# Re-ordering of the software-pipelined graph-attention step across the PE, ACT, DVE and Pool streams, with the gate product split in two

A Trainium2 kernel in raw Bass, reviewed for correctness before it was run.

## The reference

~~~python
import numpy as np
import jax
import jax.numpy as jnp
def _softmax(x, axis=-1):
    return jax.nn.softmax(x, axis=axis)
def _gelu(x):
    return jax.nn.gelu(x, approximate=True)
def _silu(x):
    return jax.nn.silu(x)
def _sigmoid(x):
    return jax.nn.sigmoid(x)
def _layernorm(x, axis=-1, eps=1e-05):
    m = jnp.mean(x, axis=axis, keepdims=True)
    v = jnp.var(x, axis=axis, keepdims=True)
    return (x - m) / jnp.sqrt(v + eps)
def _scatter_add(tgt, idx, src, axis=0):
    return tgt.at[idx].add(src)
def _segment_sum(src, seg, n):
    return jax.ops.segment_sum(src, seg, n)
kernel_name = 'mk_adj_resnorm_d2_adj_r2_78f50d'
def setup_inputs(seed: int=0):
    np.random.seed(seed)
    _w = jnp.asarray
    def _rec_inputs():
        import jax
        import jax.numpy as jnp
        _gk = jax.random.key(seed)
        x = -0.0002928 + 1 * jax.random.normal(jax.random.fold_in(_gk, 1), (16, 512, 256), jnp.float32)
        _w = (1.0 + jnp.arange(512, dtype=jnp.float32)) ** (-0.5)
        _w = _w / _w.mean()
        _pij = jnp.clip(0.03125 * _w[:, None] * _w[None, :], 0.0, 1.0)
        _a = jax.random.uniform(jax.random.fold_in(_gk, 2), (16, 512, 512)) < _pij
        adj = _a.astype(jnp.int32)
        return (x, adj)
    x, adj = _rec_inputs()
    def _L0_gnn_setup():
        import jax, jax.numpy as jnp
        import numpy as np
        ALPHA = 0.2
        def _leaky(x):
            return jnp.where(x >= 0, x, ALPHA * x)
        key = jax.random.key(seed)
        k1, k2, k3, k4 = jax.random.split(key, 4)
        B, N, F_in, F_out = (4, 1024, 256, 256)
        h = jax.random.normal(k1, (B, N, F_in), dtype=jnp.float32)
        W = jax.random.normal(k2, (F_in, F_out), dtype=jnp.float32) * 0.05
        a = jax.random.normal(k3, (2 * F_out, 1), dtype=jnp.float32) * 0.05
        adj = jax.random.randint(k4, (B, N, N), 0, 2, dtype=jnp.int32)
        return {'h': h, 'W': W, 'a': a, 'adj': adj}
    _L0_gnn_all = _L0_gnn_setup()
    _L0_gnn_in = {k: v for k, v in _L0_gnn_all.items() if k in ('W', 'a')}
    del _L0_gnn_all
    def _L1_gnn_setup():
        import jax, jax.numpy as jnp
        import numpy as np
        B, N, H, NH = (8, 512, 256, 8)
        DK = H // NH
        key = jax.random.key(seed)
        ks = jax.random.split(key, 6)
        x = jax.random.normal(ks[0], (B, N, H), dtype=jnp.float32)
        adj = jax.random.randint(ks[1], (B, N, N), 0, 2, dtype=jnp.int32)
        adj = jnp.maximum(adj, jnp.eye(N, dtype=jnp.int32)[None])
        s = 1.0 / np.sqrt(H)
        Wq = jax.random.normal(ks[2], (H, H), dtype=jnp.float32) * s
        Wk = jax.random.normal(ks[3], (H, H), dtype=jnp.float32) * s
        Wv = jax.random.normal(ks[4], (H, H), dtype=jnp.float32) * s
        Wg = jax.random.normal(ks[5], (H, 2 * H), dtype=jnp.float32) * (1.0 / np.sqrt(2 * H))
        bg = jnp.zeros((H,), dtype=jnp.float32)
        return {'x': x, 'adj': adj, 'Wq': Wq, 'Wk': Wk, 'Wv': Wv, 'Wg': Wg, 'bg': bg}
    _L1_gnn_all = _L1_gnn_setup()
    _L1_gnn_in = {k: v for k, v in _L1_gnn_all.items() if k in ('Wq', 'Wk', 'Wv', 'Wg', 'bg')}
    del _L1_gnn_all
    return {'x': x, 'adj': adj, 'L0_gnn_W': _L0_gnn_in['W'], 'L0_gnn_a': _L0_gnn_in['a'], 'L1_gnn_Wq': _L1_gnn_in['Wq'], 'L1_gnn_Wk': _L1_gnn_in['Wk'], 'L1_gnn_Wv': _L1_gnn_in['Wv'], 'L1_gnn_Wg': _L1_gnn_in['Wg'], 'L1_gnn_bg': _L1_gnn_in['bg']}
def reference(x, adj, L0_gnn_W, L0_gnn_a, L1_gnn_Wq, L1_gnn_Wk, L1_gnn_Wv, L1_gnn_Wg, L1_gnn_bg):
    import jax
    import jax.numpy as jnp
    def _L0_gnn_ref(h, W, a, adj):
        import jax, jax.numpy as jnp
        import numpy as np
        ALPHA = 0.2
        def _leaky(x):
            return jnp.where(x >= 0, x, ALPHA * x)
        F_out = W.shape[1]
        Wh = jnp.matmul(h, W)
        Wh_sg = jax.lax.stop_gradient(Wh)
        a1 = a[:F_out, 0]
        a2 = a[F_out:, 0]
        s_i = Wh_sg @ a1
        s_j = Wh_sg @ a2
        e = _leaky(s_i[:, :, None] + s_j[:, None, :])
        e = jnp.where(adj > 0, e, jnp.float32(-9000000000000000.0))
        attention = jax.nn.softmax(e, axis=1)
        h_prime = jnp.einsum('bij,bjf->bif', attention, Wh)
        return _leaky(h_prime)
    def _L1_gnn_ref(x, adj, Wq, Wk, Wv, Wg, bg):
        import jax, jax.numpy as jnp
        import numpy as np
        B, N, H, NH = (8, 512, 256, 8)
        DK = H // NH
        b, n, h = x.shape
        q = (x @ Wq.T).reshape(b, n, NH, DK)
        k = (x @ Wk.T).reshape(b, n, NH, DK)
        v = (x @ Wv.T).reshape(b, n, NH, DK)
        scores = jnp.einsum('bqhd,bkhd->bhqk', q, k) / jnp.sqrt(jnp.float32(DK))
        mask = (adj != 0)[:, None, :, :]
        scores = jnp.where(mask, scores, -jnp.inf)
        attn = jax.nn.softmax(scores, axis=-1)
        c = jnp.einsum('bhqk,bkhd->bqhd', attn, v).reshape(b, n, h)
        gate = jax.nn.sigmoid(jnp.concatenate([c, x], axis=2) @ Wg.T + bg)
        return gate * x + (1.0 - gate) * c
    x = _layernorm(x + _L0_gnn_ref(x, L0_gnn_W, L0_gnn_a, adj), axis=-1)
    x = _layernorm(x + _L1_gnn_ref(x, adj, L1_gnn_Wq, L1_gnn_Wk, L1_gnn_Wv, L1_gnn_Wg, L1_gnn_bg), axis=-1)
    return x
_drawn_inputs = setup_inputs
def setup_inputs(seed=0):
    import zlib
    import numpy as np
    out = dict(_drawn_inputs(seed))
    spreads = {'L1_gnn_bg': (0.0, 0.49)}
    factors = {}
    for name, (base, spread) in spreads.items():
        noise = np.random.default_rng([zlib.crc32(name.encode()), seed]).standard_normal(out[name].shape)
        drawn = base * np.exp(spread * noise) if base else spread * noise
        out[name] = jnp.asarray(drawn.astype(out[name].dtype))
    for name, factor in factors.items():
        out[name] = (out[name] * factor).astype(out[name].dtype)
    return out
~~~

## The kernel before

This version passed the check below.

Parts that the change does not touch are left out, as marked.

~~~python
from contextlib import ExitStack
import concourse.bass as bass
from concourse import mybir
ALU = mybir.AluOpType
ACT = mybir.ActivationFunctionType
F32 = mybir.dt.float32
F32R = mybir.dt.float32r
BF16 = mybir.dt.bfloat16
I32 = mybir.dt.int32
P = 128
B, N, H, NH = 16, 512, 256, 8
DK = H // NH
NT = N // P
CT = H // P
GROUPS, GH = 2, 4
ALPHA = 0.2
EPS = 1e-5
SCALE = float(DK) ** -0.5
MASKED = -float(2 ** 53)
EMPTY = MASKED / 2
CONSTS = 2
S_TILES = GH * NT
ST_TILES = GH
class Batch:
    def __init__(self, base, i=None, steps=0):
        self.base, self.i, self.steps = base, i, steps
    def back(self, n):
        return Batch(self.base - n, self.i, self.steps) if self.i is not None or self.base >= n else None
    def count(self, per_batch, k):
        fixed = per_batch * self.base + k
        return fixed if self.i is None else self.i * (per_batch * self.steps) + fixed
class Step:
    def __init__(self, t, i=None, steps=0):
        there = [i is not None or 0 <= t - n < B for n in range(3)]
        self.f, self.b, self.c = (Batch(t - n, i, steps) if there[n] else None for n in range(3))
# ... lines 36 to 39 left out
def gnn_kernel(nc, x, adj, w0, a_row, wqT, wkT, wvT, wgT, bg, out):
    with ExitStack() as ctx:
        def sb(name, shape, dt=F32):
            return ctx.enter_context(nc.sbuf_tensor(name, shape, dt))
        def psum(name, shape):
            return ctx.enter_context(nc.psum_tensor(name, shape, F32))
        def sem(name):
            return ctx.enter_context(nc.semaphore(name))
# ... lines 48 to 210 left out
        def _(sp):
# ... lines 212 to 218 left out
            sp.dma_start(a2_row[:], a_row[1:2, :].broadcast_to([P, H])).then_inc(weights_loaded, 16)
            sp.dma_start(half_bg[:], bg).then_inc(weights_loaded, 16)
            def number(batch):
                value = batch.count(1, 0)
# ... lines 223 to 234 left out
            def step(st):
# ... lines 236 to 273 left out
                if c:
# ... lines 275 to 278 left out
                    sp.dma_start(out[bass.ds(finished, 1)].rearrange("b (t p) f -> p (b t) f", p=P),
                                 x1T.rearrange("p c (t f) -> p (c t) f", f=H)).then_inc(out_stored, 16)
            run(step, sp)
            sp.wait_ge(out_stored, 16 * B)
        @block.tensor
        def _(pe):
            def score_tiles(batch, g, first, count):
                for i in range(first, first + count):
                    s, qt, n = GH * g + i // NT, i % NT, S_TILES * g + i
# ... lines 288 to 291 left out
                    pe.matmul(s_ps[:, n % 2, :], q_stack[0:96, s, qt * P:(qt + 1) * P], k_stack[0:96, s, :],
                              start=True, stop=True).then_inc(s_ready, 1)
            def st_pair(batch, par, k):
                u = k // 2
                g, kt = u // NT, u % NT
                if k % (2 * NT) == 0:
                    pe.wait_ge(max_rows_loaded[g], batch.count(32, 32))
                for h4 in (2 * (k % 2), 2 * (k % 2) + 1):
# ... lines 300 to 303 left out
                    pe.matmul(st_ps[:, n % 2, :], k_stack[0:98, s, kt * P:(kt + 1) * P], q_stack[0:98, s, :],
                              start=False, stop=True).then_inc(st_ready, 1)
            def attend_values(batch, par, u):
                g, kt = u // NT, u % NT
                pe.wait_ge(probs_ready, batch.count(32, GH * (u + 1)))
# ... lines 309 to 320 left out
                                     start=True, stop=True, skip_group_check=True)
                last.then_inc(sums_ready, 1)
            def turn_maxima(batch, g):
                pe.wait_ge(neg_split, batch.count(2, g + 1))
                pe.transpose(misc_ps[0:2 * S_TILES, 0:P], neg_parts[:, g, :], ident[:]).then_inc(max_turned, 1)
            def turn_rows(j, src, done):
                for tt in range(NT):
                    last = pe.transpose(work_ps[:, j, tt * P:tt * P + P], src[:, tt, j * P:j * P + P], ident[:])
                last.then_inc(done, 1)
            def project_nodes(j, a_parts, w_parts, par, done, tiles=(0, 1)):
                pick = (lambda w, ct, tt: w[:, ct, tt * P:tt * P + P]) if par is None else \
                    (lambda w, ct, tt: w[:, par, ct, tt * P:tt * P + P])
                for a in tiles:
                    last = split_product(pe, work_ps[:, j, a * H:a * H + H], (a_parts, w_parts),
                                         lambda w, ct: pick(w, ct, 2 * j + a), lambda w, ct: w[:, ct, :])
                if 1 in tiles:
                    last.then_inc(done, 1)
            def project_features(j, w_parts, par, done):
                split_product(pe, work_ps[:, j, :], (w_parts, (x1_hi, x1_lo)),
                              lambda w, ct: w[:, ct, j * P:j * P + P], lambda a, ct: a[:, par, ct, :]
                              ).then_inc(done, 1)
            def turn_adj(j):
                bank = work_ps[:, j, :].bitcast(BF16)
                for a in range(2):
                    jt = 2 * j + a
                    for it in range(NT):
                        last = pe.transpose(bank[:, a * N + it * P:a * N + it * P + P],
                                            adj_code[:, it, jt * P:jt * P + P], ident_bf[:])
                last.then_inc(adjT_ready, 1)
            def attend0(it):
                for jt in range(NT):
                    last = pe.matmul(work_ps[:, it // 2, (it % 2) * H:(it % 2) * H + H],
                                     work_a[:, jt, it * P:it * P + P], wh[:, jt, :], start=(jt == 0),
                                     stop=(jt == NT - 1))
                last.then_inc(att0_ready, 1)
            def gate(par, ft):
                cols = slice(ft * P, ft * P + P)
                for ct in range(CT):
                    pe.matmul(work_ps[:, ft, :], wgc[:, ct, cols], cT[:, par, ct, :], start=(ct == 0), stop=False)
                for ct in range(CT):
                    for n, (w, xx) in enumerate(((wgx_hi, x1_hi), (wgx_lo, x1_hi), (wgx_hi, x1_lo))):
                        last = pe.matmul(work_ps[:, ft, :], w[:, ct, cols], xx[:, par, ct, :],
                                         start=False, stop=(ct == CT - 1 and n == 2))
                last.then_inc(gate_ready, 1)
            def turn_result(j):
                for a in range(2):
                    tt = 2 * j + a
                    for ct in range(CT):
                        last = pe.transpose(work_ps[:, j, a * H + ct * P:a * H + ct * P + P],
                                            diff[:, ct, tt * P:tt * P + P], ident[:])
                last.then_inc(y1_turned, 1)
            pe.wait_ge(consts_made, CONSTS)
            pe.wait_ge(weights_ready, 1)
            def step(st):
                f, b, c, par, alt = st.f, st.b, st.c, st.par, 1 - st.par
                if f:
                    pe.wait_ge(x_loaded, f.count(16, 16))
                    if f.back(3):
                        pe.wait_ge(out_ready, f.back(3).count(1, 1))
                    elif f.back(1):
                        pe.wait_ge(v_copied, f.back(1).count(2, 2))
                    turn_rows(0, x_in, xT_ready)
                    turn_rows(1, x_in, xT_ready)
                if c:
                    st_pair(c, par, 15)
                if b:
                    score_tiles(b, 0, 6, 2)
                if c:
                    attend_values(c, par, 7)
                if b:
                    score_tiles(b, 0, 8, 2)
                if b:
                    score_tiles(b, 0, 10, 2)
                w0_parts = (x_hi, x_lo), (w0_hi, w0_lo)
                if f:
                    pe.wait_ge(x_split, f.count(2, 2))
                    project_nodes(0, *w0_parts, None, wh_ready)
                if b:
                    score_tiles(b, 0, 12, 2)
                if f:
                    project_nodes(1, *w0_parts, None, wh_ready, (0,))
                if b:
                    score_tiles(b, 0, 14, 2)
                if f:
                    project_nodes(1, *w0_parts, None, wh_ready, (1,))
                    pe.wait_ge(adj_coded, f.count(1, 1))
                    pe.wait_ge(wh_copied, f.count(2, 1))
                    turn_adj(0)
                if b:
                    if c:
                        pe.wait_ge(rec_ready, c.count(2, 1))
                    else:
                        pe.wait_ge(logits_masked, b.count(4, 4))
                    turn_maxima(b, 0)
                if f:
                    pe.wait_ge(wh_copied, f.count(2, 2))
                    turn_adj(1)
                    if b:
                        pe.wait_ge(max_rows_copied, b.count(2, 1))
                    split_product(pe, misc_ps[:], ((wa1_hi, wa1_lo), (x_hi, x_lo)),
                                  lambda w, ct: w[:, ct, :], lambda a, ct: a[:, ct, :]).then_inc(s_i_ready, 1)
                if b:
                    st_pair(b, alt, 0)
                    st_pair(b, alt, 1)
                    score_tiles(b, 1, 0, 2)
                    st_pair(b, alt, 2)
                if c:
                    if f:
                        pe.wait_ge(logits_masked, f.count(4, 4))
                    elif b:
                        pe.wait_ge(max_rows_copied, b.count(2, 1))
                    else:
                        pe.wait_ge(rec_ready, c.count(2, 1))
                    row_sums(c, 1)
                if b:
                    attend_values(b, alt, 0)
                    st_pair(b, alt, 3)
                    st_pair(b, alt, 4)
                    attend_values(b, alt, 1)
                    score_tiles(b, 1, 2, 2)
                    st_pair(b, alt, 5)
                if c:
                    pe.wait_ge(c_ready, c.count(2, 2))
                    if f:
                        pe.wait_ge(masks_ready, f.count(2, 2))
                    elif c.back(1):
                        pe.wait_ge(out_ready, c.back(1).count(1, 1))
                    gate(par, 0)
                if b:
                    score_tiles(b, 1, 4, 2)
                if c:
                    gate(par, 1)
                if f:
                    pe.wait_ge(probs0_ready, f.count(4, 4))
                    pe.wait_ge(wh_scaled, f.count(1, 1))
                for it in range(NT):
                    if b:
                        score_tiles(b, 1, 6 + 2 * it, 2)
                    if f:
                        if it % 2 == 0:
                            if c:
                                pe.wait_ge(tanh_ready, c.count(2, it // 2 + 1))
                            else:
                                pe.wait_ge(masks_ready, f.count(2, it // 2 + 1))
                        attend0(it)
                if b:
                    score_tiles(b, 1, 14, 2)
                    st_pair(b, alt, 6)
                    st_pair(b, alt, 7)
                    attend_values(b, alt, 2)
                    if c:
                        pe.wait_ge(rec_ready, c.count(2, 2))
                    elif f:
                        pe.wait_ge(logits_masked, f.count(4, 4))
                    turn_maxima(b, 1)
                    attend_values(b, alt, 3)
                    st_pair(b, alt, 8)
                if f:
                    pe.wait_ge(x1_ready, f.count(1, 1))
                    for j in range(2):
                        pe.wait_ge(att0_leaky, f.count(2, j + 1))
                        turn_rows(j, y, x1T_ready)
                if b:
                    st_pair(b, alt, 9)
                if f:
                    pe.wait_ge(x1_split, f.count(2, 2))
                    project_features(0, (wq_hi, wq_lo), par, q_ready)
                    project_features(1, (wq_hi, wq_lo), par, q_ready)
                if b:
                    attend_values(b, alt, 4)
                    st_pair(b, alt, 10)
                if f:
                    for j in range(2):
# ... lines 494 to 498 left out
                if b:
                    st_pair(b, alt, 11)
                if f:
                    for j in range(2):
# ... lines 503 to 506 left out
                if c:
                    pe.wait_ge(y1T_ready, c.count(1, 1))
                    for j in range(2):
                        if f:
                            pe.wait_ge(v_copied, f.count(2, j + 1))
                        else:
                            pe.wait_ge(tanh_ready, c.count(2, j + 1))
                        turn_result(j)
                if b:
                    st_pair(b, alt, 12)
                if f:
                    score_tiles(f, 0, 0, 2)
                if b:
                    st_pair(b, alt, 13)
                if f:
                    score_tiles(f, 0, 2, 2)
                if b:
                    attend_values(b, alt, 6)
                    st_pair(b, alt, 14)
                if f:
                    score_tiles(f, 0, 4, 2)
            run(step, pe)
        @block.scalar
        def _(act):
            def exp_pair(batch, k):
                u = k // 2
                g, kt = u // NT, u % NT
                if k % 2 == 0 and (g or batch.back(1)):
                    act.wait_ge(av_done, batch.count(8, u - NT + 1))
                    if kt == NT - 1:
                        act.wait_ge(sums_ready, batch.count(2, g))
                    else:
                        act.wait_ge(probs_added, batch.count(6, 3 * (g - 1) + kt + 1))
                for h4 in (2 * (k % 2), 2 * (k % 2) + 1):
                    n = GH * u + h4
                    act.wait_ge(st_ready, batch.count(32, n + 1))
                    act.activation(probs[:, kt, h4, :], st_ps[:, n % 2, :], ACT.Exp, scale=SCALE
                                   ).then_inc(probs_ready, 1)
            def copy_group(batch, par, g):
                act.wait_ge(av_done, batch.count(8, NT * (g + 1)))
                if batch.back(2):
                    act.wait_ge(mixed, batch.back(2).count(1, 1))
                act.copy(cT[:, par, g, :], av_ps[:]).then_inc(av_copied, 1)
            def copy_max_rows(batch, g):
                act.wait_ge(max_turned, batch.count(2, g + 1))
                if batch.back(1):
                    act.wait_ge(max_rows_loaded[g], batch.back(1).count(32, 32))
                act.copy(max_rows[:, g, :], misc_ps[0:2 * S_TILES, 0:P]).then_inc(max_rows_copied, 1)
                act.wait_ge(max_rows_copied, batch.count(2, g + 1))
                if batch.back(1):
                    act.wait_ge(st_ready, batch.back(1).count(32, 16 * (g + 1)))
                for r in range(2):
                    dst = q_stack[96 + r:97 + r, GH * g:GH * g + GH, :].bitcast(F32)
                    act.dma_start(dst.rearrange("r s (t q) -> r (s t) q", q=P),
                                  max_rows[S_TILES * r:S_TILES * r + S_TILES, g, :]
                                  ).then_inc(max_rows_loaded[g], 16)
            def step(st):
                f, b, c, par, alt = st.f, st.b, st.c, st.par, 1 - st.par
                if f:
                    for j in range(2):
                        act.wait_ge(xT_ready, f.count(2, j + 1))
                        act.copy(x_hi[:, j, :], work_ps[:, j, :]).then_inc(x_hi_ready, 1)
                if c:
                    exp_pair(c, 15)
                    copy_group(c, par, 1)
                if f:
                    for j in range(2):
                        act.wait_ge(wh_ready, f.count(2, j + 1))
                        act.copy(wh[:, 2 * j:2 * j + 2, :], work_ps[:, j, :].rearrange("p (a f) -> p a f", a=2)
                                 ).then_inc(wh_copied, 1)
                if b:
                    copy_max_rows(b, 0)
                if b:
                    exp_pair(b, 0)
                    exp_pair(b, 1)
                    exp_pair(b, 2)
                    exp_pair(b, 3)
                    exp_pair(b, 4)
                    exp_pair(b, 5)
                if f:
                    act.wait_ge(z_steps, f.count(3, 3))
                    for jt in range(NT):
                        act.wait_ge(logits_leaky, f.count(4, jt + 1))
                        act.activation(work_a[:, jt, :], work_a[:, jt, :], ACT.Exp, bias=neg_max0[:, jt:jt + 1],
                                       accum_out=sum0[:, jt:jt + 1]).then_inc(probs0_ready, 1)
                if c:
                    if c.back(1):
                        act.wait_ge(y1T_ready, c.back(1).count(1, 1))
                    for j in range(2):
                        act.wait_ge(gate_ready, c.count(2, j + 1))
                        act.activation(mix[:, j, :], work_ps[:, j, :], ACT.Tanh, bias=half_bg[:, j:j + 1], scale=0.5
                                       ).then_inc(tanh_ready, 1)
                if f:
                    for j in range(2):
                        act.wait_ge(att0_ready, f.count(4, 2 * j + 2))
                        act.mul(work_b[:, j, :], work_ps[:, j, :], ALPHA).then_inc(att0_sloped, 1)
                if b:
                    exp_pair(b, 6)
                    exp_pair(b, 7)
                    copy_max_rows(b, 1)
                    exp_pair(b, 8)
                if f:
                    if c:
                        act.wait_ge(x1T_rebuilt, c.count(1, 1))
                    for j in range(2):
                        act.wait_ge(x1T_ready, f.count(2, j + 1))
                        act.copy(x1_hi[:, par, j, :], work_ps[:, j, :]).then_inc(x1_hi_ready, 1)
                if b:
                    copy_group(b, alt, 0)
                    exp_pair(b, 9)
                if f:
                    for j in range(2):
                        act.wait_ge(q_ready, f.count(2, j + 1))
                        act.copy(work_a[:, j, :].bitcast(F32R), work_ps[:, j, :]).then_inc(q_hi_ready, 1)
                if b:
                    exp_pair(b, 10)
                if f:
                    for j in range(2):
                        act.wait_ge(k_ready, f.count(2, j + 1))
                        act.copy(work_b[:, j, :].bitcast(F32R), work_ps[:, j, :]).then_inc(k_hi_ready, 1)
                if b:
                    exp_pair(b, 11)
                if f:
                    for j in range(2):
# ... lines 631 to 649 left out
        def _(dve):
            def max_tiles(batch, par, g, first, count):
                if first == 0 and batch.back(1):
                    dve.wait_ge(neg_split, batch.back(1).count(2, g + 1))
                for i in range(first, first + count):
                    qt, n = i % NT, S_TILES * g + i
# ... lines 656 to 661 left out
            def split_maxima(batch, g):
                dve.wait_ge(s_maxed, batch.count(32, 16 * (g + 1)))
                if batch.back(1):
                    dve.wait_ge(max_turned, batch.back(1).count(2, g + 1))
                hi, lo = neg_parts[:, g, 0:S_TILES], neg_parts[:, g, S_TILES:2 * S_TILES]
                dve.tensor_scalar(hi.bitcast(F32R), row_max[:, g, :], -1.0, None, ALU.mult
                                  ).then_inc(neg_hi_ready, 1)
                dve.wait_ge(neg_hi_ready, batch.count(2, g + 1))
                dve.scalar_tensor_tensor(out=lo.bitcast(F32R), in0=row_max[:, g, :], scalar=-1.0, in1=hi,
                                         op0=ALU.mult, op1=ALU.subtract).then_inc(neg_split, 1)
            def flag_rows(batch, par):
                dve.tensor_scalar(nonempty[:], row_max[:, 0, 0:NT], EMPTY, None, ALU.is_gt
# ... lines 674 to 677 left out
                if batch.back(2):
                    dve.wait_ge(rstd1f_ready, batch.back(2).count(1, 1))
                dve.tensor_tensor(row_flag[:, par, :], nonempty[:], inv_nonempty[:], ALU.mult
                                  ).then_inc(row_flag_ready, 1)
            def lo_part(j, dst, hi, done):
                dve.tensor_tensor(dst, work_ps[:, j, :], hi, ALU.subtract).then_inc(done, 1)
            def normalise_group(batch, par, g):
                if g or batch.back(1):
# ... lines 686 to 689 left out
                dve.wait_ge(av_copied, batch.count(2, g + 1))
                dve.tensor_tensor(cT[:, par, g, :], cT[:, par, g, :], rec[:], ALU.mult).then_inc(c_ready, 1)
            def code_adj(batch, par):
                dve.wait_ge(adj_loaded, batch.count(16, 16))
                dve.tensor_copy(adj_code[:], adj_in[:])
                dve.tensor_scalar(mask_q[:, par], adj_in[:], 0.0, MASKED, ALU.is_equal, ALU.mult
                                  ).then_inc(adj_coded, 1)
            def step(st):
                f, b, c, par, alt = st.f, st.b, st.c, st.par, 1 - st.par
                if st.first:
                    code_adj(f, par)
                if b:
                    max_tiles(b, alt, 0, 6, 2)
                if f:
                    for j in range(2):
                        dve.wait_ge(x_hi_ready, f.count(2, j + 1))
                        lo_part(j, x_lo[:, j, :], x_hi[:, j, :], x_split)
                if b:
                    max_tiles(b, alt, 0, 8, 8)
                    split_maxima(b, 0)
                    flag_rows(b, alt)
                if f:
                    copied = in_register(dve, f.count(2, 2))
                    dve.wait_ge(consts_made, CONSTS)
                    dve.wait_ge(wh_copied, copied)
                    for tt in range(NT):
                        last = dve.tensor_tensor_reduce(y[:, tt, :], wh[:, tt, :], a2_row[:], 1.0, 0.0, ALU.mult,
                                                        ALU.add, s_j[:, tt:tt + 1])
                    last.then_inc(s_j_ready, 1)
                    if c:
                        dve.wait_ge(st_ready, c.count(32, 32))
                    for j in range(2):
# ... lines 722 to 724 left out
                        dve.tensor_scalar(mask_k[:, par, 2 * j:2 * j + 2, :], src, 0.0, MASKED, ALU.is_equal,
                                          ALU.mult).then_inc(masks_ready, 1)
                    if b:
                        for hh in range(4):
# ... lines 729 to 732 left out
                    dve.wait_ge(consts_made, CONSTS)
                    dve.wait_ge(masks_ready, made)
                    dve.wait_ge(s_i_ready, summed)
                    for jt in range(NT):
# ... lines 737 to 740 left out
                    dve.wait_ge(s_j_ready, f.count(1, 1))
                    dve.tensor_tensor(z_max[:], max_i[:], s_j[:], ALU.add).then_inc(z_steps, 1)
                    dve.wait_ge(z_steps, f.count(3, 1))
                    dve.tensor_scalar(z_slope[:], z_max[:], -ALPHA, None, ALU.mult).then_inc(z_steps, 1)
                    dve.wait_ge(z_steps, f.count(3, 2))
                    dve.scalar_tensor_tensor(out=neg_max0[:], in0=z_max[:], scalar=-1.0, in1=z_slope[:],
                                             op0=ALU.mult, op1=ALU.min).then_inc(z_steps, 1)
                if b:
                    max_tiles(b, alt, 1, 0, 2)
# ... lines 750 to 764 left out
                for j in range(2):
                    if f:
                        dve.wait_ge(att0_sloped, f.count(2, j + 1))
                        dve.tensor_tensor(y[:, 2 * j:2 * j + 2, :].rearrange("p a f -> p (a f)"), work_ps[:, j, :],
                                          work_b[:, j, :], ALU.max).then_inc(att0_leaky, 1)
                    if b:
                        max_tiles(b, alt, 1, 12 + 2 * j, 2)
# ... lines 772 to 785 left out
                if f:
                    dve.wait_ge(rstd0_ready, f.count(1, 1))
                    for tt in range(NT):
                        last = dve.tensor_scalar(y[:, tt, :], y[:, tt, :], mv0[:, tt, 0:1], rstd0[:, tt:tt + 1],
                                                 ALU.subtract, ALU.mult)
                    last.then_inc(x1_ready, 1)
                if c:
                    dve.wait_ge(diff_ready, c.count(1, 1))
                    dve.wait_ge(tanh_ready, c.count(2, 2))
                    dve.scalar_tensor_tensor(out=mix[:], in0=mix[:], scalar=1.0, in1=diff[:], op0=ALU.add,
                                             op1=ALU.mult).then_inc(gated, 1)
                    dve.wait_ge(gated, c.count(1, 1))
                    dve.scalar_tensor_tensor(out=mix[:], in0=mix[:], scalar=0.5, in1=cT[:, par], op0=ALU.mult,
                                             op1=ALU.add).then_inc(mixed, 1)
                if f:
                    if c:
                        dve.wait_ge(x1T_rebuilt, c.count(1, 1))
                    for j in range(2):
                        dve.wait_ge(x1_hi_ready, f.count(2, j + 1))
                        lo_part(j, x1_lo[:, par, j, :], x1_hi[:, par, j, :], x1_split)
                if st.next:
                    code_adj(st.next, alt)
                if f:
                    for j in range(2):
                        dve.wait_ge(q_hi_ready, f.count(2, j + 1))
                        lo_part(j, work_a[:, 2 + j, :].bitcast(F32R), work_a[:, j, :], q_split)
                    for j in range(2):
                        dve.wait_ge(k_hi_ready, f.count(2, j + 1))
                        lo_part(j, work_b[:, 2 + j, :].bitcast(F32R), work_b[:, j, :], k_split)
                if b:
                    normalise_group(b, alt, 0)
                if c:
                    dve.wait_ge(y1_turned, c.count(2, 2))
                    for tt in range(NT):
                        last = dve.bn_stats(stats1[:, tt, :], work_ps[:, tt // 2, (tt % 2) * H:(tt % 2) * H + H])
                    last.then_inc(stats1_ready, 1)
                    counted = in_register(dve, c.count(1, 1))
# ... lines 823 to 827 left out
                if f:
                    max_tiles(f, par, 0, 0, 2)
                if c:
                    dve.wait_ge(rstd1_ready, c.count(1, 1))
                    dve.wait_ge(row_flag_ready, c.count(1, 1))
                    dve.tensor_tensor(rstd1f[:], rstd1[:], row_flag[:, par, :], ALU.mult).then_inc(rstd1f_ready, 1)
                    dve.wait_ge(rstd1f_ready, c.count(1, 1))
                    dve.scalar_tensor_tensor(out=shift1[:], in0=mv1[:, :, 0], scalar=-1.0, in1=rstd1f[:],
                                             op0=ALU.mult, op1=ALU.mult).then_inc(shift1_ready, 1)
                if f:
                    max_tiles(f, par, 0, 2, 4)
            dve.memset(ones32[:], 1.0)
            dve.memset(minus_half[:], -0.5)
            dve.memset(wa1_lo[:].bitcast(F32), 1.0)
            dve.memset(k_stack[96:98].bitcast(F32), 1.0).then_inc(consts_made, 1)
            dve.wait_ge(weights_loaded, 9 * 16)
            staged = [(work_a[:, 0, :], w0_hi, w0_lo), (work_a[:, 1, :], wq_hi, wq_lo),
                      (work_a[:, 2, :], wk_hi, wk_lo), (work_a[:, 3, :], wv_hi, wv_lo),
                      (work_b[:, 0, :], wgx_hi, wgx_lo)]
            flat = "p c f -> p (c f)"
# ... lines 848 to 850 left out
            for src, hi, lo in staged:
                dve.tensor_tensor(lo.rearrange(flat), src, hi.rearrange(flat), ALU.subtract)
            dve.tensor_scalar(half_bg[:], half_bg[:], 0.5, None, ALU.mult)
            for ct in range(CT):
                dve.tensor_tensor_reduce(y[:, ct, :], work_a[:, 0, ct * H:ct * H + H], work_b[:, 1, 0:H], 1.0, 0.0,
                                         ALU.mult, ALU.add, wa1[:, ct:ct + 1]).then_inc(weights_hi, 1)
            dve.wait_ge(weights_hi, 7)
            dve.wait_ge(consts_made, CONSTS)
# ... lines 859 to 868 left out
        def _(pool):
# ... lines 870 to 875 left out
            def add_probs(batch, u):
                g, kt = u // NT, u % NT
                pool.wait_ge(av_done, batch.count(8, u + 1))
                if kt > 1:
                    pool.wait_ge(probs_added, batch.count(6, 3 * g + kt - 1))
                pool.tensor_tensor(probs[:, kt], probs[:, kt], probs[:, kt - 1], ALU.add).then_inc(probs_added, 1)
            def step(st):
                f, b, c, par = st.f, st.b, st.c, st.par
                if c:
                    add_probs(c, 7)
                    if c.back(1):
                        pool.wait_ge(out_stored, c.back(1).count(16, 16))
                    pool.tensor_tensor(x1T[:], x1_hi[:, par], x1_lo[:, par], ALU.add).then_inc(x1T_rebuilt, 1)
                if f:
                    for jt in range(NT):
                        masked = in_register(pool, f.count(4, jt + 1))
                        pool.wait_ge(consts_made, CONSTS)
                        pool.wait_ge(logits_masked, masked)
                        pool.tensor_scalar(work_b[:, jt, :], work_a[:, jt, :], s_j[:, jt:jt + 1], ALPHA, ALU.add,
                                           ALU.mult).then_inc(logits_sloped, 1)
                if b:
                    add_probs(b, 1)
                if f:
                    summed = in_register(pool, f.count(1, 1))
                    pool.wait_ge(consts_made, CONSTS)
                    pool.wait_ge(rsum0_ready, summed)
                    for jt in range(NT):
                        last = pool.tensor_scalar(wh[:, jt, :], wh[:, jt, :], rsum0[:, jt:jt + 1], 1.0, ALU.mult,
                                                  ALU.mult)
                    last.then_inc(wh_scaled, 1)
                if c:
                    pool.wait_ge(x1T_rebuilt, c.count(1, 1))
                    pool.wait_ge(c_ready, c.count(2, 2))
                    pool.tensor_tensor(diff[:], x1T[:], cT[:, par], ALU.subtract).then_inc(diff_ready, 1)
                if f:
                    for j in range(2):
                        pool.wait_ge(att0_leaky, f.count(2, j + 1))
                        pool.tensor_tensor(y[:, 2 * j:2 * j + 2, :], y[:, 2 * j:2 * j + 2, :],
                                           x_in[:, 2 * j:2 * j + 2, :], ALU.add).then_inc(res0_added, 1)
                    counted = in_register(pool, f.count(1, 1))
                    pool.wait_ge(consts_made, CONSTS)
                    pool.wait_ge(mv0_ready, counted)
                    pool.tensor_scalar(var0[:], mv0[:, :, 1], EPS, 1.0, ALU.add, ALU.mult).then_inc(var0_ready, 1)
                    pool.wait_ge(var0_ready, f.count(1, 1))
                    pool.tensor_tensor(rstd0[:], var0[:], minus_half[:], ALU.pow).then_inc(rstd0_ready, 1)
# ... lines 921 to 923 left out
                if c:
                    pool.wait_ge(mixed, c.count(1, 1))
                    pool.tensor_tensor(diff[:], mix[:], x1T[:], ALU.add).then_inc(y1T_ready, 1)
                if c:
                    counted = in_register(pool, c.count(1, 1))
                    pool.wait_ge(consts_made, CONSTS)
                    pool.wait_ge(mv1_ready, counted)
                    pool.tensor_scalar(var1[:], mv1[:, :, 1], EPS, 1.0, ALU.add, ALU.mult).then_inc(var1_ready, 1)
                    pool.wait_ge(var1_ready, c.count(1, 1))
                    pool.tensor_tensor(rstd1[:], var1[:], minus_half[:], ALU.pow).then_inc(rstd1_ready, 1)
# ... lines 934 to 938 left out
def kernel(x, adj, L0_gnn_W, L0_gnn_a, L1_gnn_Wq, L1_gnn_Wk, L1_gnn_Wv, L1_gnn_Wg, L1_gnn_bg):
# ... lines 940 to 942 left out
    from concourse.bass_utils import run_bass_kernel_spmd as _run
    def tiles(w):
        w = _np.asarray(w)
        return _np.ascontiguousarray(w.reshape(-1, P, w.shape[1]).transpose(1, 0, 2).reshape(P, -1))
# ... lines 947 to 958 left out
    args = [nc.dram_tensor(f"in_{k}", a.shape, _mybir.dt.from_np(a.dtype), kind="ExternalInput").ap()
            for k, a in ins.items()]
    args.append(nc.dram_tensor("out_x", (B, N, H), F32, kind="ExternalOutput").ap())
# ... lines 962 to 965 left out
~~~

## The change

The change re-interleaves one pipeline step so that PE has other work while it waits on the exponentials, the row maxima and the gate. `gate` is split into `gate_c` and `gate_x`, and the second half of the gate moves behind layer 0's attention product; its tanh moves to match. Score tiles 6 and 7 move into the tail of the previous step, `project_nodes` loses its partial form, and Pool and DVE steps are re-ordered so that layer 0's chain is served first.

~~~diff
--- before.py
+++ after.py
@@ -326,16 +326,15 @@
             def turn_rows(j, src, done):
                 for tt in range(NT):
                     last = pe.transpose(work_ps[:, j, tt * P:tt * P + P], src[:, tt, j * P:j * P + P], ident[:])
                 last.then_inc(done, 1)
-            def project_nodes(j, a_parts, w_parts, par, done, tiles=(0, 1)):
+            def project_nodes(j, a_parts, w_parts, par, done):
                 pick = (lambda w, ct, tt: w[:, ct, tt * P:tt * P + P]) if par is None else \
                     (lambda w, ct, tt: w[:, par, ct, tt * P:tt * P + P])
-                for a in tiles:
+                for a in range(2):
                     last = split_product(pe, work_ps[:, j, a * H:a * H + H], (a_parts, w_parts),
                                          lambda w, ct: pick(w, ct, 2 * j + a), lambda w, ct: w[:, ct, :])
-                if 1 in tiles:
-                    last.then_inc(done, 1)
+                last.then_inc(done, 1)
             def project_features(j, w_parts, par, done):
                 split_product(pe, work_ps[:, j, :], (w_parts, (x1_hi, x1_lo)),
                               lambda w, ct: w[:, ct, j * P:j * P + P], lambda a, ct: a[:, par, ct, :]
                               ).then_inc(done, 1)
@@ -352,12 +351,14 @@
                     last = pe.matmul(work_ps[:, it // 2, (it % 2) * H:(it % 2) * H + H],
                                      work_a[:, jt, it * P:it * P + P], wh[:, jt, :], start=(jt == 0),
                                      stop=(jt == NT - 1))
                 last.then_inc(att0_ready, 1)
-            def gate(par, ft):
+            def gate_c(par, ft):
                 cols = slice(ft * P, ft * P + P)
                 for ct in range(CT):
                     pe.matmul(work_ps[:, ft, :], wgc[:, ct, cols], cT[:, par, ct, :], start=(ct == 0), stop=False)
+            def gate_x(par, ft):
+                cols = slice(ft * P, ft * P + P)
                 for ct in range(CT):
                     for n, (w, xx) in enumerate(((wgx_hi, x1_hi), (wgx_lo, x1_hi), (wgx_hi, x1_lo))):
                         last = pe.matmul(work_ps[:, ft, :], w[:, ct, cols], xx[:, par, ct, :],
                                          start=False, stop=(ct == CT - 1 and n == 2))
@@ -380,30 +381,23 @@
                     elif f.back(1):
                         pe.wait_ge(v_copied, f.back(1).count(2, 2))
                     turn_rows(0, x_in, xT_ready)
                     turn_rows(1, x_in, xT_ready)
+                if b:
+                    score_tiles(b, 0, 8, 2)
                 if c:
                     st_pair(c, par, 15)
                 if b:
-                    score_tiles(b, 0, 6, 2)
+                    score_tiles(b, 0, 10, 4)
+                if f:
+                    pe.wait_ge(x_split, f.count(2, 2))
+                    project_nodes(0, (x_hi, x_lo), (w0_hi, w0_lo), None, wh_ready)
+                if b:
+                    score_tiles(b, 0, 14, 2)
                 if c:
                     attend_values(c, par, 7)
-                if b:
-                    score_tiles(b, 0, 8, 2)
-                if b:
-                    score_tiles(b, 0, 10, 2)
-                w0_parts = (x_hi, x_lo), (w0_hi, w0_lo)
-                if f:
-                    pe.wait_ge(x_split, f.count(2, 2))
-                    project_nodes(0, *w0_parts, None, wh_ready)
-                if b:
-                    score_tiles(b, 0, 12, 2)
-                if f:
-                    project_nodes(1, *w0_parts, None, wh_ready, (0,))
-                if b:
-                    score_tiles(b, 0, 14, 2)
-                if f:
-                    project_nodes(1, *w0_parts, None, wh_ready, (1,))
+                if f:
+                    project_nodes(1, (x_hi, x_lo), (w0_hi, w0_lo), None, wh_ready)
                     pe.wait_ge(adj_coded, f.count(1, 1))
                     pe.wait_ge(wh_copied, f.count(2, 1))
                     turn_adj(0)
                 if b:
@@ -411,8 +405,11 @@
                         pe.wait_ge(rec_ready, c.count(2, 1))
                     else:
                         pe.wait_ge(logits_masked, b.count(4, 4))
                     turn_maxima(b, 0)
+                if f:
+                    pe.wait_ge(wh_copied, f.count(2, 2))
+                    turn_adj(1)
                 if f:
                     pe.wait_ge(wh_copied, f.count(2, 2))
                     turn_adj(1)
                     if b:
@@ -420,10 +417,10 @@
                     split_product(pe, misc_ps[:], ((wa1_hi, wa1_lo), (x_hi, x_lo)),
                                   lambda w, ct: w[:, ct, :], lambda a, ct: a[:, ct, :]).then_inc(s_i_ready, 1)
                 if b:
                     st_pair(b, alt, 0)
+                    score_tiles(b, 1, 0, 2)
                     st_pair(b, alt, 1)
-                    score_tiles(b, 1, 0, 2)
                     st_pair(b, alt, 2)
                 if c:
                     if f:
                         pe.wait_ge(logits_masked, f.count(4, 4))
@@ -432,10 +429,10 @@
                     else:
                         pe.wait_ge(rec_ready, c.count(2, 1))
                     row_sums(c, 1)
                 if b:
+                    st_pair(b, alt, 3)
                     attend_values(b, alt, 0)
-                    st_pair(b, alt, 3)
                     st_pair(b, alt, 4)
                     attend_values(b, alt, 1)
                     score_tiles(b, 1, 2, 2)
                     st_pair(b, alt, 5)
@@ -444,44 +441,53 @@
                     if f:
                         pe.wait_ge(masks_ready, f.count(2, 2))
                     elif c.back(1):
                         pe.wait_ge(out_ready, c.back(1).count(1, 1))
-                    gate(par, 0)
+                    gate_c(par, 0)
+                    gate_x(par, 0)
                 if b:
                     score_tiles(b, 1, 4, 2)
-                if c:
-                    gate(par, 1)
+                    st_pair(b, alt, 6)
+                    attend_values(b, alt, 2)
                 if f:
                     pe.wait_ge(probs0_ready, f.count(4, 4))
                     pe.wait_ge(wh_scaled, f.count(1, 1))
                 for it in range(NT):
                     if b:
                         score_tiles(b, 1, 6 + 2 * it, 2)
                     if f:
-                        if it % 2 == 0:
-                            if c:
-                                pe.wait_ge(tanh_ready, c.count(2, it // 2 + 1))
-                            else:
-                                pe.wait_ge(masks_ready, f.count(2, it // 2 + 1))
+                        if it == 0 and c:
+                            pe.wait_ge(tanh_ready, c.count(2, 1))
+                        elif it == 0:
+                            pe.wait_ge(masks_ready, f.count(2, 2))
                         attend0(it)
                 if b:
                     score_tiles(b, 1, 14, 2)
-                    st_pair(b, alt, 6)
                     st_pair(b, alt, 7)
-                    attend_values(b, alt, 2)
+                if c:
+                    if f:
+                        pe.wait_ge(att0_leaky, f.count(2, 2))
+                    gate_c(par, 1)
+                if b:
                     if c:
                         pe.wait_ge(rec_ready, c.count(2, 2))
                     elif f:
                         pe.wait_ge(logits_masked, f.count(4, 4))
                     turn_maxima(b, 1)
+                if c:
+                    gate_x(par, 1)
+                if b:
                     attend_values(b, alt, 3)
+                if f:
+                    pe.wait_ge(x1_ready, f.count(1, 1))
+                    for j in range(2):
+                        if j == 1 and c:
+                            pe.wait_ge(tanh_ready, c.count(2, 2))
+                        else:
+                            pe.wait_ge(att0_leaky, f.count(2, j + 1))
+                        turn_rows(j, y, x1T_ready)
+                if b:
                     st_pair(b, alt, 8)
-                if f:
-                    pe.wait_ge(x1_ready, f.count(1, 1))
-                    for j in range(2):
-                        pe.wait_ge(att0_leaky, f.count(2, j + 1))
-                        turn_rows(j, y, x1T_ready)
-                if b:
                     st_pair(b, alt, 9)
                 if f:
                     pe.wait_ge(x1_split, f.count(2, 2))
                     project_features(0, (wq_hi, wq_lo), par, q_ready)
@@ -521,11 +527,14 @@
                 if f:
                     score_tiles(f, 0, 2, 2)
                 if b:
                     attend_values(b, alt, 6)
+                if f:
+                    score_tiles(f, 0, 4, 2)
+                if b:
                     st_pair(b, alt, 14)
                 if f:
-                    score_tiles(f, 0, 4, 2)
+                    score_tiles(f, 0, 6, 2)
             run(step, pe)
         @block.scalar
         def _(act):
             def exp_pair(batch, k):
@@ -559,8 +568,12 @@
                     dst = q_stack[96 + r:97 + r, GH * g:GH * g + GH, :].bitcast(F32)
                     act.dma_start(dst.rearrange("r s (t q) -> r (s t) q", q=P),
                                   max_rows[S_TILES * r:S_TILES * r + S_TILES, g, :]
                                   ).then_inc(max_rows_loaded[g], 16)
+            def tanh_gate(batch, ft):
+                act.wait_ge(gate_ready, batch.count(2, ft + 1))
+                act.activation(mix[:, ft, :], work_ps[:, ft, :], ACT.Tanh, bias=half_bg[:, ft:ft + 1], scale=0.5
+                               ).then_inc(tanh_ready, 1)
             def step(st):
                 f, b, c, par, alt = st.f, st.b, st.c, st.par, 1 - st.par
                 if f:
                     for j in range(2):
@@ -591,28 +604,28 @@
                                        accum_out=sum0[:, jt:jt + 1]).then_inc(probs0_ready, 1)
                 if c:
                     if c.back(1):
                         act.wait_ge(y1T_ready, c.back(1).count(1, 1))
-                    for j in range(2):
-                        act.wait_ge(gate_ready, c.count(2, j + 1))
-                        act.activation(mix[:, j, :], work_ps[:, j, :], ACT.Tanh, bias=half_bg[:, j:j + 1], scale=0.5
-                                       ).then_inc(tanh_ready, 1)
+                    tanh_gate(c, 0)
+                if b:
+                    exp_pair(b, 6)
                 if f:
                     for j in range(2):
                         act.wait_ge(att0_ready, f.count(4, 2 * j + 2))
                         act.mul(work_b[:, j, :], work_ps[:, j, :], ALPHA).then_inc(att0_sloped, 1)
                 if b:
-                    exp_pair(b, 6)
                     exp_pair(b, 7)
                     copy_max_rows(b, 1)
-                    exp_pair(b, 8)
+                if c:
+                    tanh_gate(c, 1)
                 if f:
                     if c:
                         act.wait_ge(x1T_rebuilt, c.count(1, 1))
                     for j in range(2):
                         act.wait_ge(x1T_ready, f.count(2, j + 1))
                         act.copy(x1_hi[:, par, j, :], work_ps[:, j, :]).then_inc(x1_hi_ready, 1)
                 if b:
+                    exp_pair(b, 8)
                     copy_group(b, alt, 0)
                     exp_pair(b, 9)
                 if f:
                     for j in range(2):
@@ -697,10 +710,8 @@
             def step(st):
                 f, b, c, par, alt = st.f, st.b, st.c, st.par, 1 - st.par
                 if st.first:
                     code_adj(f, par)
-                if b:
-                    max_tiles(b, alt, 0, 6, 2)
                 if f:
                     for j in range(2):
                         dve.wait_ge(x_hi_ready, f.count(2, j + 1))
                         lo_part(j, x_lo[:, j, :], x_hi[:, j, :], x_split)
@@ -793,17 +804,18 @@
                     dve.wait_ge(diff_ready, c.count(1, 1))
                     dve.wait_ge(tanh_ready, c.count(2, 2))
                     dve.scalar_tensor_tensor(out=mix[:], in0=mix[:], scalar=1.0, in1=diff[:], op0=ALU.add,
                                              op1=ALU.mult).then_inc(gated, 1)
+                if f:
+                    if c:
+                        dve.wait_ge(x1T_rebuilt, c.count(1, 1))
+                    for j in range(2):
+                        dve.wait_ge(x1_hi_ready, f.count(2, j + 1))
+                        lo_part(j, x1_lo[:, par, j, :], x1_hi[:, par, j, :], x1_split)
+                if c:
                     dve.wait_ge(gated, c.count(1, 1))
                     dve.scalar_tensor_tensor(out=mix[:], in0=mix[:], scalar=0.5, in1=cT[:, par], op0=ALU.mult,
                                              op1=ALU.add).then_inc(mixed, 1)
-                if f:
-                    if c:
-                        dve.wait_ge(x1T_rebuilt, c.count(1, 1))
-                    for j in range(2):
-                        dve.wait_ge(x1_hi_ready, f.count(2, j + 1))
-                        lo_part(j, x1_lo[:, par, j, :], x1_hi[:, par, j, :], x1_split)
                 if st.next:
                     code_adj(st.next, alt)
                 if f:
                     for j in range(2):
@@ -834,9 +846,9 @@
                     dve.wait_ge(rstd1f_ready, c.count(1, 1))
                     dve.scalar_tensor_tensor(out=shift1[:], in0=mv1[:, :, 0], scalar=-1.0, in1=rstd1f[:],
                                              op0=ALU.mult, op1=ALU.mult).then_inc(shift1_ready, 1)
                 if f:
-                    max_tiles(f, par, 0, 2, 4)
+                    max_tiles(f, par, 0, 2, 6)
             dve.memset(ones32[:], 1.0)
             dve.memset(minus_half[:], -0.5)
             dve.memset(wa1_lo[:].bitcast(F32), 1.0)
             dve.memset(k_stack[96:98].bitcast(F32), 1.0).then_inc(consts_made, 1)
@@ -882,18 +894,19 @@
             def step(st):
                 f, b, c, par = st.f, st.b, st.c, st.par
                 if c:
                     add_probs(c, 7)
-                    if c.back(1):
-                        pool.wait_ge(out_stored, c.back(1).count(16, 16))
-                    pool.tensor_tensor(x1T[:], x1_hi[:, par], x1_lo[:, par], ALU.add).then_inc(x1T_rebuilt, 1)
                 if f:
                     for jt in range(NT):
                         masked = in_register(pool, f.count(4, jt + 1))
                         pool.wait_ge(consts_made, CONSTS)
                         pool.wait_ge(logits_masked, masked)
                         pool.tensor_scalar(work_b[:, jt, :], work_a[:, jt, :], s_j[:, jt:jt + 1], ALPHA, ALU.add,
                                            ALU.mult).then_inc(logits_sloped, 1)
+                if c:
+                    if c.back(1):
+                        pool.wait_ge(out_stored, c.back(1).count(16, 16))
+                    pool.tensor_tensor(x1T[:], x1_hi[:, par], x1_lo[:, par], ALU.add).then_inc(x1T_rebuilt, 1)
                 if b:
                     add_probs(b, 1)
                 if f:
                     summed = in_register(pool, f.count(1, 1))
~~~

## The check

The check is the build for the chip, then a run in the instruction-level simulator with its race detector on. The run must end, and the outputs must be finite and agree with the reference within bounds. The ways it can end:

A. it passes
B. a data race: two accesses to the same memory (SBUF, PSUM or DRAM) that nothing orders, a PSUM bank conflict among them
C. a semaphore race: a wait that different increments can meet, or an increment or clear that is not ordered with a wait and can change what the wait sees
D. deadlock or hang: instructions wait on each other for ever, whether the build finds the cycle, the simulator stops, or the run times out
E. NaN or inf turns up in an output or on the way
F. wrong values: finite, but they differ from the reference by more than the check allows
G. a read of memory that was never written or still holds another tile's data, or an access out of bounds
H. the build refuses the kernel: no space, an operand or instruction that the hardware rules do not allow, or a check of the builder such as low-precision accumulation
I. the chip stops the program with an error

## The review, before the run

**Adjacency transposes (least trust).** After the change PE runs this for every `f`:
- `turn_adj(0)`;
- `turn_maxima(b, 0)` when there is a `b`;
- a new `if f:` block with `pe.wait_ge(wh_copied, f.count(2, 2))` and `turn_adj(1)`;
- the old `if f:` block, which still begins with the same wait and `turn_adj(1)`.

The hunk adds three lines and removes none, so bank 1 is transposed twice per batch.

Each call ends in `last.then_inc(adjT_ready, 1)`. The semaphore now gains 3 per batch. The unchanged consumer is the DVE `mask_k` loop over `j`. Its wait is in omitted lines, but the old producer gave 2 per batch, so it must be of the form `f.count(2, j + 1)`.

Batch 0: the first `turn_adj(1)` brings `adjT_ready` to 2, and DVE may then read `work_ps[:, 1, :]` into `mask_k`. PE's second `turn_adj(1)` writes that same bank. Its only wait, on `wh_copied`, is already met and says nothing about the DVE read. No `masks_ready` wait stands between them; the first comes later, before `gate_c(par, 0)` or `attend0(0)`. So a DVE read and a PE write of one PSUM bank are unordered in the very first step. The second write carries the same values, but that orders nothing. DVE may in fact arrive late because of the four `tensor_tensor_reduce` calls, but that is only timing.

Batch 1: DVE waits for 3 and 4. Value 3 was already reached by batch 0's extra increment, so bank 0 may be read before this batch's `turn_adj(0)`. Value 4 comes from `turn_adj(0)`, so the bank 1 read is not ordered after any bank 1 transpose of this batch. For batch t the waits are 2t+1 and 2t+2 while the true producers give 3t+1 and 3t+2, so the slack grows with t. The masks could also come out wrong.

All increments come from PE in program order, so no wait is ambiguous about which increment meets it. Too many increments cannot block a `wait_ge`.

**Gate and attention banks.** These are safe.
- `gate_c(par, 0)` follows `masks_ready` 2. `attend0(0)` follows `tanh_ready` 1, or `masks_ready` 2 without `c`.
- `attend0(2)` writes bank 1 with no tanh wait, but the gate no longer uses that bank before it.
- `gate_c(par, 1)` waits `att0_leaky` 2, which DVE raises after `att0_sloped`, so both readers of bank 1 are done.
- `turn_rows(1, y, …)` waits `tanh_ready` 2, and `turn_rows(0, …)` waits `att0_leaky` 1.
- The group opened by `gate_c(par, 1)` stays open across `turn_maxima`, which writes `misc_ps`, and is closed by `gate_x`.

**Score tiles.** Group 0 is now 0–7 in the tail and 8–9, 10–13, 14–15 in the next step. DVE takes 0–1, then `max_tiles(f, par, 0, 2, 6)`, then 8–15. Order and total of 16 agree, and the two slots do not block.

**ST pairs and exponentials.** PE issues pairs 0–15 in order and ACT consumes them in order. `attend_values(b, alt, 2)` needs 12 probabilities, which are pairs 0–5, all earlier on ACT. Pair 6 on ACT precedes the `att0_ready` waits, and PE issues it before `attend0`.

**Deadlock.** `tanh_gate(c, 1)` needs `gate_x(par, 1)`, which follows `turn_maxima(b, 1)`. That needs `neg_split` and `rec_ready`, neither of which depends on the second tanh. DVE's `tanh_ready` 2 wait stands after `x1_ready`. No cycle found.

**Pool and DVE moves.** `x1T_rebuilt` still precedes its waiters. `x1_split` before `mixed` touches different buffers, and DVE still waits `gated` before the second use of `mix`.

**`project_nodes`.** One increment per `j`, two per batch, as before.

**Shapes, dtypes, numerics.** Unchanged.

Chances: A 3%, B 86%, C 4%, D 2%, E 1%, F 3%, G 0.5%, H 0.4%, I 0.1%.

Forecast: B

## The result

The version failed with a data race.

~~~text
PsumBankConflict: PSUM bank conflict (core 0): DVE READ(work_ps) and the earlier PE WRITE(work_ps) both use PSUM bank 1, partitions 0-31, and nothing orders them: the earlier instruction is PE instruction #56 and engine DVE is only synchronized with PE instructions through #48. Two engines may not access one 2048-byte PSUM bank within the same 32-partition quadrant at the same time, reads included and whether or not their bytes overlap (here partitions 0-127 on PE and 0-127 on DVE): the bank is one single-ported RAM per partition and the hardware does not arbitrate. On trn2 the NEFF runs to completion and NRT reports TRAINIUM_NC_ERROR_TYPE_PSUM_COLLISION (NRT_EXEC_COMPLETED_WITH_ERR, code 1004), a colliding read can return corrupted data and a colliding Activation or DVE write is mostly dropped; measured for every pairing of a PE write, an Activation read or write and a DVE read or write in one block, clean across quadrants and across banks. Order the two with a semaphore wait, or put them on different banks. (neuron-cc's scheduler fences such pairs, in a pass concourse does not run; Tile serializes the accesses to each PSUM bank.)
Prior Instruction I-500 :  PE Matmult out=[dt.bfloat16@work_ps_set+1920:[[2048, 128], [1, 128]]] in=[dt.bfloat16@ident_bf_set:[[128, 128], [1, 128]], dt.bfloat16@adj_code_set+1920:[[2048, 128], [1, 128]]] start_tensor_calc=True stop_tensor_calc=True is_transpose=True tile_size=(128, 128) tile_position=(0, 0)  update:S[adjT_ready]++1
Current Instruction I-5416 : DVE TensorScalarPtr wait:S[adjT_ready]>=2 out=[dt.bfloat16@mask_0_set+1024:[[2048, 128], [1, 1024]]] in=[dt.bfloat16@work_ps_set+1024:[[2048, 128], [1, 1024]], 0, -9007199254740992] op0=AluOpType.is_le reverse0=False op1=AluOpType.mult reverse1=False apply_transpose=False is_tensor_scalar_addr=False is_scalar_tensor_tensor=False is_tensor_tensor_scan=False negate_second_output=False 
~~~

## The repair

A later version passed the same check. Against the failing version:

~~~diff
--- before.py
+++ after.py
@@ -403,21 +403,18 @@
                 if b:
                     if c:
                         pe.wait_ge(rec_ready, c.count(2, 1))
                     else:
                         pe.wait_ge(logits_masked, b.count(4, 4))
                     turn_maxima(b, 0)
                 if f:
                     pe.wait_ge(wh_copied, f.count(2, 2))
                     turn_adj(1)
-                if f:
-                    pe.wait_ge(wh_copied, f.count(2, 2))
-                    turn_adj(1)
                     if b:
                         pe.wait_ge(max_rows_copied, b.count(2, 1))
                     split_product(pe, misc_ps[:], ((wa1_hi, wa1_lo), (x_hi, x_lo)),
                                   lambda w, ct: w[:, ct, :], lambda a, ct: a[:, ct, :]).then_inc(s_i_ready, 1)
                 if b:
                     st_pair(b, alt, 0)
                     score_tiles(b, 1, 0, 2)
                     st_pair(b, alt, 1)
                     st_pair(b, alt, 2)
~~~

## Why

**The fault.** The change adds an `if f:` block holding `pe.wait_ge(wh_copied, f.count(2, 2))` and `turn_adj(1)`. It leaves the old block, which opens with the same two lines, directly after it. PE therefore transposes the second half of the adjacency codes into `work_ps[:, 1, :]` twice per batch, and `turn_adj` ends each time with `last.then_inc(adjT_ready, 1)`. The semaphore gains 3 per batch instead of 2.

**How the message arises, batch 0.**
- `turn_adj(0)` brings `adjT_ready` to 1. The first `turn_adj(1)` brings it to 2.
- The DVE instruction in the message waits `S[adjT_ready]>=2` and reads `work_ps_set+1024` for 1024 bf16 elements, which is all of bank 1. It writes `mask_0_set+1024`. It is not the printed `mask_k` call, which uses `is_equal` and raises `masks_ready`, but an `is_le` mask for layer 0 with `j` = 1, from the omitted lines. Its wait is now met.
- PE goes straight into the second `turn_adj(1)`. Its `wh_copied` wait was met before the first call, and that semaphore counts ACT copies, not DVE reads.
- So nothing orders DVE's read of the bank with the second write.

The numbers agree. One `turn_adj` call is 2 × `NT` = 8 transposes. The tool says DVE is synchronized through PE #48 and names the write as #56, which is exactly one call later.

The write's addresses fit the last transpose of a `turn_adj(1)`. In `work_ps`, 1920 − 1024 = 896 = 512 + 3 × 128, which is `a` = 1, `it` = 3. In `adj_code`, 1920 = 3 × 512 + 3 × 128, which is `it` = 3, `jt` = 3. It also carries the `adjT_ready` increment.

The second write stores the same codes from `adj_code`. That does not excuse it, since a bank conflict concerns access at one time, not the data.

**Later batches (not run).** If the DVE waits keep the form `f.count(2, j + 1)`, batch t waits for 2t + 1 and 2t + 2. PE reaches 3t + 1 after `turn_adj(0)` and 3t + 2 after the first `turn_adj(1)`. From batch 1 on, `adjT_ready` no longer orders the reads of that batch behind the transposes they need, and the slack grows by one per batch. Wrong masks would then be possible. The simulator stopped earlier, so this is arithmetic from the code only.

**The repair.** It deletes one `if f:` line, one `wh_copied` wait and one `turn_adj(1)`, and the two blocks merge into one. All three lines belong to the duplicate:
- Removing the call takes away the unordered write and restores 2 increments per batch, so the waits again name the transposes they need.
- The removed wait was redundant, because the surviving one is identical.
- The removed `if f:` line only joins the blocks.

This cures the cause: no wait was added and no check was bypassed. The repair touches nothing else and the repaired version passed. The rest of the re-ordering, including the split gate, the moved score tiles and the Pool and DVE moves, is therefore not at fault in this check.

**Not settled.** The DVE loop's wait lines are among the omitted ones. The message shows only the value 2, so the form for later batches is inferred from the old producer count. No output values of the failing version are shown.

## On a chip

It can do harm on a chip: the PSUM page of the Trainium skill says a PE write and a VectorE read of one bank and quadrant at the same time raise `PSUM_COLLISION`, end the run with status 1004 and can give the reader wrong data. Whether the two overlap in batch 0 depends on timing, because DVE first runs four `tensor_tensor_reduce` calls; no chip run is shown. If the omitted DVE waits keep the form inferred above, the surplus increments would also let later batches' mask reads run ahead of their transposes, again depending on timing.

## The review in hindsight

The review named the fault and the right letter. The deciding step was reading the hunk by its signs: "The hunk adds three lines and removes none, so bank 1 is transposed twice per batch." It then counted `adjT_ready` at 3 per batch against an old producer of 2.

It next asked what orders the repeated write behind the reader, and saw that the `wh_copied` wait "is already met and says nothing about the DVE read". That gave the pair the tool reported: a DVE read of bank 1 after `adjT_ready` 2 and the second PE write, in the first step. The read the tool named fills `mask_0` where the review spoke of `mask_k`, but it is of the same bank, and the argument is the same.

It also handled two tempting excuses properly. Equal data does not order two accesses, and DVE's likely lateness is only timing. Its argument against a semaphore race, that all increments come from PE in program order, agrees with what the tool reported first.

The moves it marked safe are consistent with the repaired version, which keeps them and passes. No real flaw appears in the steps that led to the forecast.

## What to carry to other kernels

When a change moves a block within an instruction stream, check that every added call has a matching removal; a call left in both places runs twice. Then recount each semaphore that call raises, per trip, against the waits of its consumers: surplus increments do not block a `wait_ge`, they can let it pass too early. A repeated write of identical data still needs ordering against the readers of its PSUM bank, and a wait that was already met before the first write gives none.
